# A change to a kernel

A Trainium2 kernel in raw Bass. Each change is traced through the code before it is run; then its result is given, and at the end why.

## The inputs

The reference program's inputs, by name, type and shape:

~~~text
L0_attn_hidden_states: float32 [2, 1024, 256]
L0_attn_Wx: float32 [128, 256]
L0_attn_bx: float32 [128]
L0_attn_Wz: float32 [512, 256]
L0_attn_bz: float32 [512]
L0_attn_conv_w: float32 [512, 1, 4]
L0_attn_conv_b: float32 [512]
L0_attn_WB: float32 [128, 256]
L0_attn_WC: float32 [512, 256]
L0_attn_Wdt_down: float32 [128, 256]
L0_attn_Wdt: float32 [512, 128]
L0_attn_bdt: float32 [512]
L0_attn_A_log: float32 [512, 16]
L0_attn_D: float32 [512]
L0_attn_Wout: float32 [256, 512]
L0_attn_bout: float32 [256]
L0_ffn_gate_kernel: float32 [256, 8]
L0_ffn_w0_kernel: float32 [8, 256, 512]
L0_ffn_w1_kernel: float32 [8, 256, 512]
L0_ffn_wo_kernel: float32 [8, 512, 256]
L0_c: float32 [2, 256]
L0_wmod: float32 [256, 1536]
~~~

## The kernel

This version passes the check below. Parts that the changes do not touch are left out, as marked.

~~~python
import itertools
from contextlib import ExitStack
import numpy as np
import concourse.bass as bass
from concourse import mybir
F32 = mybir.dt.float32
BF16 = mybir.dt.bfloat16
U32 = mybir.dt.uint32
I32 = mybir.dt.int32
ALU = mybir.AluOpType
ACT = mybir.ActivationFunctionType
AX = mybir.AxisListType
P = 128
NB = 2
L = 1024
DM = 256
DIN = 512
DXB = 128
DS = 16
DC = 4
NE = 8
MLP = 512
T = NB * L
NT = T // P
NTB = L // P
KD = DM // P
CH = DIN // P
HF = 512
BLK = P // DS
NG = NB * CH
GS = NG * DS
HC = P // DS
HB = P // (DIN // DXB) // DS
PARTS = 3
KM = MLP // P
LAG = 4
RC = 4
HR = 4
PR = 2
SHARED = (2, 6, 10, 14)
OWN = DS - len(SHARED)
NS = (2 * T - NE) // P + NE
EPS = 1e-5
XW = DM + 5
BX, CB, BDT, DD, BZ, CW, AL = 0, CH, 2 * CH, 3 * CH, 4 * CH, 5 * CH, 5 * CH + CH * DC
NCOL = AL + DIN // BLK
CI8, CIS, CYW, CTRI = P, P + NE, P + NE + NS, P + NE + NS + 2 * P - BLK
SPAIRS = (NS - 3) // 2
RT = T + P
XR = NE * RT + 8 * P
NQ = 4
TQ = NT // NQ
NX = NS - NE
assert NS % 2 and NS - T * 2 // P <= 8
def adaln_mamba_moe(nc, x, cols, rows, consts, sels, cT, wmod, wx, wz, wB, wC, wdd, wdt, wout, gate, w0, w1, wo, out):
    ctx = ExitStack()
    with ctx:
        def sb(name, shape, dt=F32):
            return ctx.enter_context(nc.sbuf_tensor(name, shape, dt))
        def sem(name):
            return ctx.enter_context(nc.semaphore(name))
        xs_dram = nc.dram_tensor("expert_in_scratch", (XR, XW), F32, kind="Internal").ap()
        rows_dram = nc.dram_tensor("mod_rows_scratch", (NB, 4 * DM), F32, kind="Internal").ap()
        B_dram = nc.dram_tensor("B_parts_scratch", (NG, PARTS, 32, L), BF16, kind="Internal").ap()
        A_dram = nc.dram_tensor("A_scratch", (DIN, DS), F32, kind="Internal").ap()
        C_dram = nc.dram_tensor("C_scratch", (NB * DIN, L), F32, kind="Internal").ap()
        du_dram = nc.dram_tensor("du_scratch", (NG, P, L), F32, kind="Internal").ap()
        PS = ctx.enter_context(nc.psum_tensor("PS", [P, 8, HF], F32))
        x_tok = sb("x_tok", [P, NT, DM])
        hT = sb("hT", [P, KD, T])
        uT = sb("uT", [P, NB * CH, L])
# ... lines 72 to 106 left out
        Y = sb("Y", [P, NB * CH * L])
        POOL = 2 * NE * KD * MLP + NT * XW
        pool = sb("pool", [P, POOL])
        def carve(area, size):
            at = [0]
            def take(n, dt=F32):
                words = n if dt is not BF16 else n // 2
                a = area[:, at[0]:at[0] + words]
                at[0] += words
                assert at[0] <= size, at[0]
                return a if dt is F32 else a.bitcast(dt)
            return take
# ... lines 119 to 150 left out
        szT = Y[:, :].rearrange("p (g n) -> p g n", n=L)
# ... lines 152 to 214 left out
        B_hi, B_rest, B_mid, B_lo = (sem(n) for n in ("B_hi", "B_rest", "B_mid", "B_lo"))
        B_out, C_out = sem("B_out"), [sem("C_out0"), sem("C_out1")]
        c_over, passed = sem("c_over"), sem("passed")
        sel_done, stk_free = sem("sel_done"), sem("stk_free")
        stk_in, crep_in = [sem("stk_in0"), sem("stk_in1")], [sem(f"crep_in{h}") for h in range(RC)]
        brep_mm, exp_done, dbu_done, ud_done = sem("brep_mm"), sem("exp_done"), sem("dbu_done"), sem("ud_done")
        spread_in, shared_done = sem("spread_in"), sem("shared_done")
        scan_done, prod_done, ysum_done, yev_done = sem("scan_done"), sem("prod_done"), sem("ysum_done"), sem("yev_done")
        d_done, zero_rows, xs_zeroed, z_mm, sz_done = (sem(n) for n in ("d_done", "zero_rows", "xs_zeroed", "z_mm", "sz_done"))
        folded, gated, bout_done = (sem(n) for n in ("folded", "gated", "bout_done"))
        regated = sem("regated")
        o_mm, x2_step, stat2_done, aggr2_done, rstd2_done, centred = (
            sem(n) for n in ("o_mm", "x2_step", "stat2_done", "aggr2_done", "rstd2_done", "centred"))
        h2_rows, h2_mm, h2_done, g_mm = (sem(n) for n in ("h2_rows", "h2_mm", "h2_done", "g_mm"))
        route_step, gap_done, ex_done, max_done, index_done, picked, rank_mm, rank_read, count_mm = (
            sem(n) for n in ("route_step", "gap_done", "ex_done", "max_done", "index_done", "picked", "rank_mm", "rank_read", "count_mm"))
        w01_in, wo_in, sent, xg_in = sem("w01_in"), sem("wo_in"), [sem(f"sent{q}") for q in range(NQ)], [sem("xg_in0"), sem("xg_in1")]
        xT_mm, xT_done, h0_mm, h01_mm, sil_done, inter_done = (sem(n) for n in ("xT_mm", "xT_done", "h0_mm", "h01_mm", "sil_done", "inter_done"))
        iT_mm, iT_done, oe_mm, yo_done = (sem(n) for n in ("iT_mm", "iT_done", "oe_mm", "yo_done"))
# ... lines 234 to 238 left out
        def o_bank(t):
            return (4, 5)[t] if t < 2 else (t - 2) % 4
        def by_place(rows):
            return rows.rearrange("(h b) n -> b h n", h=HC)
        def owned_to(k):
            return k - shared_to(k)
        def shared_to(k):
            return sum(j < k for j in SHARED)
        def pair(bank):
            return PS[:, bank:bank + 2, :].rearrange("p a n -> p (a n)")
        x_dram = x.rearrange("(t p) n -> p t n", p=P)
# ... lines 250 to 252 left out
        def _(sp):
            wmod_rows = wmod.rearrange("(k p) n -> p k n", p=P)
            def x_rows(q):
                sp.dma_start(x_tok[:, 4 * q:4 * q + 4, :], x_dram[:, 4 * q:4 * q + 4, :]).then_inc(x_in[q], 16)
# ... lines 257 to 285 left out
            sp.dma_start(grow[:, :, :, :].rearrange("p b i n -> p (b i n)"),
                         rows_dram.rearrange("b n -> (b n)").unsqueeze(0).broadcast_to([P, NB * 4 * DM])).then_inc(grow_in, 16)
            def C_to_dram(b, c):
                sp.wait_ge(C_copied, b * CH + c + 2)
                sp.dma_start(C_dram[b * DIN + c * P:b * DIN + c * P + P, :], C_st[:, c % 2, :]).then_inc(C_out[c % 2], 16)
            def taps_of(c):
                for k in range(DC):
                    sp.dma_start(taps[P // DC * k:P // DC * (k + 1), c % 2, :],
                                 x_pad[P // CH * c:P // CH * (c + 1), k:k + L]).then_inc(taps_in[c % 2], 16)
            def du_to_dram(g):
                sp.wait_ge(du_made, g + 1)
                sp.dma_start(du_dram[g], du_st[g % 2]).then_inc(du_out[g % 2], 16)
# ... lines 298 to 313 left out
            def B_of(g2, r):
                sp.dma_start(stk[0:PARTS * 32, r, :],
                             B_dram[bass.ds(g2 * 2 + r, 1)].rearrange("g a i n -> (g a i) n")).then_inc(stk_in[r], 16)
            def du_of(g2, r):
                sp.dma_start(du[:, r, :], du_dram[bass.ds(g2 * 2 + r, 1)].rearrange("g p n -> (g p) n")).then_inc(du_in[r], 16)
            sp.wait_ge(z_mm, 1)
            sp.wait_ge(B_out, 16 * CH * (1 + NB))
# ... lines 321 to 329 left out
            def emptied(n):
                first = n * RT if n < NE else NE * RT + (n - NE) * P
                sp.dma_start(xs_dram[first:first + P, :], zrow[:, :]).then_inc(xs_zeroed, 16)
            sp.sem_inc(prod_done, RC)
            def w0_of(e):
                sp.wait_ge(exp_done, DS * (e + 1))
                sp.dma_start(w0_sb[:, e], w0[e].rearrange("(k p) n -> p k n", p=P)).then_inc(w01_in, 16)
            def C_of(g2, last):
                for r in range(2):
                    for k in range(DS):
# ... lines 340 to 342 left out
                        sp.dma_start(crep[k % RC],
                                     C_dram.rearrange("(h s) n -> h s n", s=DS)[bass.ds((g2 * 2 + r) * HC, HC), k, :]
                                     .unsqueeze(0).broadcast_to([DS, HC, L])).then_inc(crep_in[k % RC], 16)
                        if last and k % 2:
                            emptied(r * NE + k // 2)
# ... lines 348 to 357 left out
            sp.wait_ge(z_mm, CH)
            with sp.Fori(0, NG // 2 - 1) as g2:
                C_of(g2, False)
            C_of(NG // 2 - 1, True)
            sp.wait_ge(ysum_done, RC + NG * DS)
            w0_of(NG - 2)
            w0_of(NG - 1)
            for e in range(NE):
                sp.dma_start(w1_sb[:, e], w1[e].rearrange("(k p) n -> p k n", p=P)).then_inc(w01_in, 16)
            sp.wait_ge(gated, NG)
            for e in range(NE):
                sp.dma_start(wo_sb[:, e], wo[e].rearrange("(k p) n -> p k n", p=P)).then_inc(wo_in, 16)
            for q in range(NQ):
                tiles = slice(TQ * q, TQ * q + TQ)
                sp.wait_ge(x2_step, TQ * q + TQ)
                sp.dma_start(out_dram[:, tiles, :], x_tok[:, tiles, :]).then_inc(x2_out, 16)
            def rows_in(first, r):
                sp.dma_start(xg[:, r, :], xs_dram[bass.ds(first, P), :]).then_inc(xg_in[r], 16)
            sp.wait_ge(o_mm, NT)
            sp.wait_ge(ready_known, 1)
# ... lines 378 to 390 left out
            def row_of(slot):
                return sp.value_load(rtab[0:1, bass.ds(slot, 1)], min_val=0, max_val=XR - P)
# ... lines 393 to 403 left out
        def _(pe):
# ... lines 405 to 442 left out
                def project(bank, k_chunks, w, rhs, done):
                    for half in range(2):
                        for k in range(k_chunks):
                            m = pe.matmul(PS[:, bank + half, :], w(k), rhs(k, half), start=k == 0, stop=k == k_chunks - 1)
                    m.then_inc(done, 1)
                def h_cols(k, half):
                    return hT[:, k, bass.ds(b * L + half * HF, HF)]
                def x_of():
                    pe.wait_ge(h_done, NB * 4)
                    pe.wait_ge(u_done, b * CH + 2)
                    project(2, KD, lambda k: wx_sb[:, k, :], h_cols, x_mm)
                def conv(c):
                    pe.wait_ge(taps_in[c % 2], b * (64 * CH // 2) + (16 + 64 * (c // 2 + 1)))
                    pe.wait_ge(u_done, b * CH + (c + 1))
                    if c == 1:
                        pe.wait_ge(xpad_done, b + 1)
                    project(2 * (c % 2), 1, lambda k: w_conv[:, c, :],
                            lambda k, half: taps[:, c % 2, HF * half:HF * half + HF], conv_mm)
                def dd_of():
                    pe.wait_ge(dt_free, b * CH + 1)
                    project(4, KD, lambda k: wdd_sb[:, k, :], h_cols, six_mm)
                def B_of():
                    pe.wait_ge(C_copied, b * CH + 1)
                    project(6, KD, lambda k: wB_sb[:, k, :], h_cols, six_mm)
                def dt_of(c):
                    pe.wait_ge(dt_free, b * CH + (c + 1))
                    if c == 0:
                        pe.wait_ge(placed_w, 1)
                    project(4, 1, lambda k: wdt_sb[:, P * c:P * c + P],
                            lambda k, half: dtd[:, HF * half:HF * half + HF], dt_mm)
                def C_of(c):
                    if c == 0:
                        pe.wait_ge(wC_in, 16)
                        pe.wait_ge(six_copied, b * 2 + 2)
                    else:
                        pe.wait_ge(C_copied, b * CH + (c + 1))
                    project(6, KD, lambda k: wC_sb[:, k, P * c:P * c + P], h_cols, C_mm)
# ... lines 480 to 499 left out
            def z_of(n, bank):
                b, c = n // CH, n % CH
                pe.wait_ge(sz_done, n + 1)
                project(bank, KD, lambda k: wz_sb[:, k, P * c:P * c + P],
                        lambda k, half: hT[:, k, b * L + half * HF:b * L + half * HF + HF], z_mm)
# ... lines 505 to 526 left out
            def back(g2, r, k):
                if k == 0:
                    pe.wait_ge(yev_done, g2 * 2 + (r + 1))
                    pe.wait_ge(ud_done, g2 * 2 + (r + 1))
                    for half in range(2):
                        pe.matmul(PS[:, 6 + half, :], ident[:, :],
                                  uT[:, bass.ds(g2 * 2 + r, 1), HF * half:HF * half + HF].rearrange("p c n -> p (c n)"),
                                  start=True, stop=False)
                pe.wait_ge(prod_done, g2 * (2 * DS) + (r * DS + k + 1 + RC))
                for half in range(2):
                    m = pe.matmul(PS[:, 6 + half, :], ident[:, :], prod[:, k % PR, HF * half:HF * half + HF],
                                  start=False, stop=k == DS - 1)
                m.then_inc(ysum_done, 1)
            def outward_y(t):
                b, at = t // NTB, t % NTB * P
                if t == 0:
                    pe.wait_ge(folded, 2)
                    pe.wait_ge(gated, CH)
                    pe.wait_ge(dbu_done, 1 + NG * OWN)
                    pe.wait_ge(spread_in, NG * len(SHARED))
                if t in (2, 4):
                    pe.wait_ge(scan_done, 2 + NG * DS - (t == 2))
                if t == NTB:
                    pe.wait_ge(gated, CH * NB)
                if t >= 6:
                    pe.wait_ge(x2_step, t - 3)
                for k in range(CH):
                    m = pe.matmul(PS[:, o_bank(t), 0:DM], uT[:, b * CH + k, at:at + P], (wout0, wout_sb)[b][:, k, :],
                                  start=k == 0, stop=k == CH - 1)
                m.then_inc(o_mm, 1)
            def blocks_of(g2, last):
                for r in range(2):
                    for k in range(DS):
# ... lines 560 to 581 left out
            def turn_h2(t):
                pe.wait_ge(h2_rows, t + 1)
                if t >= 2:
                    pe.wait_ge(h2_done, t - 1)
                for k in range(KD):
                    m = pe.transpose(PS[:, 4 + t % 2, P * k:P * k + P], h2row[:, t, P * k:P * k + P], ident[:, :])
                m.then_inc(h2_mm, 1)
            def logits(t):
                q, i = t // TQ, t % TQ
                pe.wait_ge(h2_done, t + 1)
                if q >= 2 and i == 0:
                    pe.wait_ge(rank_read, q - 1)
                for k in range(KD):
                    m = pe.matmul(PS[:, 6 + q % 2, NE * i:NE * i + NE], h2s[:, t % 2, k, :], gate_sb[:, k, :],
                                  start=k == 0, stop=k == KD - 1)
                m.then_inc(g_mm, 1)
            def ranks(q):
                pe.wait_ge(picked, q + 1)
                for i in range(TQ + (q in (NQ // 2 - 1, NQ - 1))):
                    to = PS[:, 6 + q % 2, P + NE * i:P + NE * i + NE]
                    parts = [(ones, ohs[:, TQ * q + j, :]) for j in range(i)]
                    if q:
                        parts.append((ones, sums[:, q, :]))
                    if i < TQ:
                        parts.append((tri, ohs[:, TQ * q + i, :]))
                    for n, (w, rhs) in enumerate(parts):
                        m = pe.matmul(to, w, rhs, start=n == 0, stop=n == len(parts) - 1)
                m.then_inc(rank_mm, 1)
            def scored(q):
                first = TQ * q
                turn_h2(first)
                for t in range(first + 1, first + TQ):
                    turn_h2(t)
                    logits(t - 1)
                logits(first + TQ - 1)
# ... lines 617 to 630 left out
            def turn(s2, r):
                pe.wait_ge(xg_in[r], s2 * 16 + 16)
                pe.wait_ge(xT_done, s2 * 2 + (r + 1))
                for k in range(KD):
                    m = pe.transpose(PS[:, 0, P * k:P * k + P], xg[:, r, P * k:P * k + P], ident[:, :])
                m.then_inc(xT_mm, 1)
            def expert_of(s2, r):
                return pe.value_load(etab[0:1, bass.ds(s2 * 2 + r, 1)], min_val=0, max_val=NE - 1)
            def hidden(s2, r, e=None):
                if e is None:
                    e = expert_of(s2, r)
                pe.wait_ge(xT_done, s2 * 2 + (r + 2))
                pe.wait_ge(inter_done, s2 * 2 + (r + 1))
                for bank, w, ready in ((2 + 2 * r, w0_sb, h0_mm), (3 + 2 * r, w1_sb, h01_mm)):
                    for k in range(KD):
                        m = pe.matmul(PS[:, bank, :], xgT[:, r, k, :],
                                      w[:, bass.ds(e, 1), k, :].rearrange("p e n -> p (e n)"), start=k == 0, stop=k == KD - 1)
                    m.then_inc(ready, 1)
            def turn_inter(s2, r):
                pe.wait_ge(inter_done, s2 * 2 + (r + 3))
                pe.wait_ge(iT_done, s2 * 2 + (r + 1))
                for k in range(KM):
                    m = pe.transpose(PS[:, 1, P * k:P * k + P], inter[:, r, P * k:P * k + P], ident[:, :])
                m.then_inc(iT_mm, 1)
            def outward(s2, r):
                e = expert_of(s2, r)
                pe.wait_ge(iT_done, s2 * 2 + (r + 2))
                pe.wait_ge(yo_done, s2 * 2 + (r + 1))
                for k in range(KM):
                    m = pe.matmul(PS[:, 6 + r, 0:DM], intT[:, r, k, :],
                                  wo_sb[:, bass.ds(e, 1), k, :].rearrange("p e n -> p (e n)"), start=k == 0, stop=k == KM - 1)
                m.then_inc(oe_mm, 1)
# ... lines 663 to 689 left out
        def _(act):
# ... lines 691 to 703 left out
            for c in range(CH):
                act.dma_start(bx_rows[HB * DS * c:HB * DS * c + HB * DS, :],
                              cols[:, BX + c:BX + c + 1].rearrange("(h i s) n -> h i s n", h=HB, s=DS)[:, 0],
                              allow_slow_non_contiguous=True).then_inc(bx_in, 16)
            act.wait_ge(w_conv_mm, 1)
            act.activation(w_conv, PS[:, 2, :].rearrange("p (c m) -> p c m", c=CH), ACT.Copy).then_inc(w_conv_done, 1)
            act.wait_ge(mod_step, 2)
            def decay_rates():
                act.wait_ge(acol_in, 16 * CH)
                for n in range(NB):
                    act.activation(negA[:, n, :], acol[:, :, :].rearrange("p c s -> p (c s)"), ACT.Exp).then_inc(col_done, 1)
            def place_columns(dst, src):
                act.activation(dst.rearrange("p (t b h) -> p t b h", b=DS, h=HC),
                               src.rearrange("p (t h b) -> p t b h", b=DS, h=HC), ACT.Copy).then_inc(placed_w, 1)
            for b in range(NB):
                if b:
# ... lines 720 to 731 left out
            with act.Fori(0, NB) as b:
                def padded():
                    act.wait_ge(x_mm, b + 1)
                    for r in range(2):
                        act.wait_ge(taps_in[r], b * (64 * CH // 2) + 16)
                    act.activation(x_pad[:, DC - 1:DC - 1 + L], pair(2), ACT.Identity, bias=bx_rows[:, :]).then_inc(xpad_done, 1)
                def silu_u(c):
                    act.wait_ge(conv_mm, b * CH + (c + 3))
                    act.activation(uT[:, bass.ds(b * CH + c, 1), :], pair(2 * (c % 2)).unsqueeze(1), ACT.Silu,
                                   bias=col[:, CB + c:CB + c + 1]).then_inc(u_done, 1)
                def softplus_in(c):
                    act.wait_ge(dt_mm, b * CH + (c + 1))
                    act.wait_ge(sp_min, b * CH + (c + 1))
                    act.activation(spa[:, c % 2, :], pair(4), ACT.Abs, bias=bdt2[:, c:c + 1]).then_inc(sp_abs, 1)
                    act.activation(delta[:, bass.ds(b * CH + c, 1), :], pair(4).unsqueeze(1),
                                   ACT.Relu, bias=bdt2[:, c:c + 1]).then_inc(dt_free, 1)
                    act.wait_ge(sp_abs, b * CH + (c + 1))
                    act.activation(spa[:, c % 2, :], spa[:, c % 2, :], ACT.Exp, scale=-1.0).then_inc(sp_exp, 1)
                def ln_w(c):
                    act.wait_ge(sp_w, b * CH + (c + 1))
                    act.activation(spl[:, c % 2, :], spw[:, c % 2, :], ACT.Ln).then_inc(sp_ln, 1)
                act.wait_ge(six_mm, b * 2 + 1)
                act.activation(dtd, pair(4), ACT.Copy).then_inc(six_copied, 1)
                padded()
                softplus_in(0)
                act.wait_ge(six_copied, b * 2 + 2)
                act.activation(B_parts[:, 0, :], B_st, ACT.Copy).then_inc(B_hi, 1)
                softplus_in(1)
                act.wait_ge(B_rest, b + 1)
                act.activation(B_parts[:, 1, :], B_st, ACT.Copy).then_inc(B_mid, 1)
                ln_w(0)
                ln_w(1)
# ... lines 764 to 773 left out
            def spread_rows():
                act.wait_ge(sels_in, 16)
                for j in range(HB):
                    act.activation(sel[0:PARTS * 32].rearrange("p s (b j q) -> p j s b q", j=HB, b=DS)[:, j],
                                   state_rows[0:PARTS * 32, DS * j:DS * j + DS].unsqueeze(2).unsqueeze(3)
                                   .broadcast_to([PARTS * 32, DS, DS, HC // HB]), ACT.Copy).then_inc(sel_done, 1)
            for n in range(NG - 2):
                act.wait_ge(z_mm, n + 1)
                act.activation(szT[:, n, :], pair(2 * (n % 2)), ACT.Silu, bias=col[:, BZ + n % CH:BZ + n % CH + 1]).then_inc(sz_done, 1)
                if n == 1:
                    spread_rows()
# ... lines 785 to 791 left out
            def decays(g2, r, k):
                n = r * DS + k
                act.wait_ge(scan_done, g2 * (2 * DS) + (n + 1))
                act.activation(pair(2 * (k % 2)).unsqueeze(1),
                               delta[:, bass.ds(g2 * 2 + r, 1), :], ACT.Exp,
                               scale=decay[:, bass.ds(g2 * (2 * DS) + n, 1)]).then_inc(exp_done, 1)
            def spread_B(g2, r, k):
                act.wait_ge(brep_mm, g2 * (2 * DS) + (r * DS + k + 1))
                act.activation(spread[:, :], pair(4), ACT.Copy).then_inc(spread_in, 1)
            def leave(g2, r):
                act.wait_ge(ysum_done, g2 * (2 * DS) + ((r + 1) * DS + RC))
                act.sem_inc(passed, 1)
                act.activation(uT[:, bass.ds(g2 * 2 + r, 1), :], pair(6).unsqueeze(1),
                               ACT.Copy).then_inc(yev_done, 1)
            def skip(g2, r):
                chunk = uT[:, bass.ds(g2 * 2 + r, 1), :]
                act.activation(chunk, chunk, ACT.Copy, scale=Dcol[:, bass.ds(g2 * 2 + r, 1)]).then_inc(ud_done, 1)
            def keep_z(n):
                act.wait_ge(z_mm, n + 1)
                if n == NG - 1:
                    act.wait_ge(du_out[1], 16 * (NG // 2))
                act.activation(szT[:, n, :], pair(6), ACT.Identity, bias=col[:, BZ + n % CH:BZ + n % CH + 1]).then_inc(sz_done, 1)
            def late_silu():
                act.wait_ge(sz_done, 2 + NG)
                act.activation(szT[:, NG - 2:NG, :], szT[:, NG - 2:NG, :], ACT.Silu).then_inc(sz_done, 1)
            def decays_of(g2, first):
                for r in range(2):
                    for k in range(DS):
                        decays(g2, r, k)
                        if first and r == 0 and k == 0:
                            keep_z(NG - 2)
                        if first and r == 0 and k == LAG - 1:
                            keep_z(NG - 1)
                        if first and r == 1 and k == DS // 2:
                            late_silu()
                        if k == 1:
                            skip(g2, r)
                        if k + 1 in SHARED:
                            spread_B(g2, r, k + 1)
                        if k == LAG - 1 and not (first and r == 0):
                            leave(g2 - (1 - r), 1 - r)
            decays_of(0, True)
            with act.Fori(1, NG // 2) as g2:
                decays_of(g2, False)
            leave(NG // 2 - 1, 1)
            def take_h2(t):
                act.wait_ge(h2_mm, t + 1)
                if t >= 2:
                    act.wait_ge(g_mm, t - 1)
                act.activation(h2s[:, t % 2], PS[:, 4 + t % 2, 0:DM].rearrange("p (k n) -> p k n", k=KD), ACT.Copy).then_inc(h2_done, 1)
            def gap_exp(q):
                tiles = slice(TQ * q, TQ * q + TQ)
                act.wait_ge(gap_done, q + 1)
                act.activation(w12[:, 1, tiles], w12[:, 0, tiles], ACT.Exp).then_inc(ex_done, 1)
# ... lines 846 to 849 left out
            def take_rows(s2, r):
                act.wait_ge(xT_mm, s2 * 2 + (r + 1))
                act.wait_ge(h01_mm, s2 * 2 + (r + 1))
                act.activation(xgT[:, r], PS[:, 0, 0:DM].rearrange("p (k n) -> p k n", k=KD),
                               ACT.Copy).then_inc(xT_done, 1)
            def silu_h(s2, r):
                act.wait_ge(h0_mm, s2 * 2 + (r + 1))
                act.wait_ge(inter_done, s2 * 2 + (r + 1))
                act.activation(sil[:, r, :], PS[:, 2 + 2 * r, :], ACT.Silu).then_inc(sil_done, 1)
# ... lines 859 to 862 left out
            def tail(e):
                first = act.value_load(tail_row[0:1, e:e + 1], min_val=0, max_val=XR - P)
                act.dma_start(xs_dram[bass.ds(first, P), :], zrow[:, :]).then_inc(tails_out, 16)
            act.wait_ge(tails_known, 1)
            for s2 in range(2):
# ... lines 868 to 880 left out
        def _(dve):
            dve.wait_ge(ident_by_in, 16)
            dve.tensor_reduce(heads, ident_by.rearrange("p (h i s) -> p h s i", h=HB, s=DS), AX.X, ALU.add).then_inc(heads_done, 1)
            def measured_x(q):
                dve.wait_ge(x_in[q], 16)
                for t in range(4 * q, 4 * q + 4):
                    dve.bn_stats(stat[:, t, :], x_tok[:, t, :]).then_inc(stat_done, 1)
            def gathered_x(b):
                for t in range(NTB * b, NTB * b + NTB):
                    dve.wait_ge(stat_done, t + 1)
                    dve.bn_aggr(mv[:, t, :], stat[:, t, :]).then_inc(aggr_done, 1)
            def normal_x(b):
                dve.wait_ge(rstd_done, b * 2 + 2)
                for j in range(2):
                    if b:
                        dve.wait_ge(turned, (b - 1) * 2 + (j + 1))
                    for t in range(4):
                        at = b * NTB + (4 * j + t)
                        dve.tensor_scalar(xn[:, j, t, :], x_tok[:, at, :], mv[:, at, 0:1],
                                          rstd[:, at:at + 1], ALU.subtract, ALU.mult).then_inc(xn_done, 1)
# ... lines 901 to 903 left out
            dve.tensor_tensor(conv_by.rearrange("p c (k r) -> p (c k) r", k=DC),
                              heads.rearrange("p h s -> p (h s)").unsqueeze(1).broadcast_to([P, CH * DC, HB * DS]),
                              col[:, CW:CW + CH * DC].unsqueeze(2).broadcast_to([P, CH * DC, HB * DS]), ALU.mult).then_inc(conv_by_done, 1)
            measured_x(1)
            gathered_x(0)
# ... lines 909 to 948 left out
            with dve.Fori(0, NB) as b:
                def one_plus(c):
                    dve.wait_ge(sp_exp, b * CH + (c + 1))
                    dve.tensor_scalar(spw[:, c % 2, :], spa[:, c % 2, :], 1.0, None, ALU.add).then_inc(sp_w, 1)
                def rounding(c):
                    dve.wait_ge(sp_ln, b * CH + (c + 1))
                    dve.scalar_tensor_tensor(spw[:, c % 2, :], spw[:, c % 2, :], -1.0, spa[:, c % 2, :],
                                             ALU.add, ALU.subtract).then_inc(sp_k, 1)
                def delta_of(c):
                    dve.wait_ge(sp_k, b * CH + (c + 1))
                    dve.tensor_tensor(spl[:, c % 2, :], spl[:, c % 2, :], spw[:, c % 2, :], ALU.subtract).then_inc(sp_sub, 1)
                    dve.wait_ge(sp_sub, b * CH + (c + 1))
                    dve.tensor_tensor(spl[:, c % 2, :], spl[:, c % 2, :], spa[:, c % 2, :], ALU.min).then_inc(sp_min, 1)
                    dve.wait_ge(sp_min, b * CH + (c + 3))
                    dve.wait_ge(dt_free, b * CH + (c + 2))
                    chunk = delta[:, bass.ds(b * CH + c, 1), :]
                    dve.tensor_tensor(chunk, spl[:, c % 2:c % 2 + 1, :], chunk, ALU.add).then_inc(delta_done, 1)
                def copy_C(c):
                    dve.wait_ge(C_mm, b * CH + (c + 1))
                    dve.wait_ge(C_out[c % 2], b * 32 + 16 * (c // 2 + 1))
                    dve.tensor_copy(C_st[:, c % 2, :], pair(6)).then_inc(C_copied, 1)
                one_plus(0)
                dve.wait_ge(six_mm, b * 2 + 2)
                dve.wait_ge(B_out, (b + 1) * (16 * CH))
                dve.tensor_copy(B_st, pair(6)).then_inc(six_copied, 1)
                dve.wait_ge(B_hi, b + 1)
                dve.tensor_tensor(B_st, B_st, B_parts[:, 0, :], ALU.subtract).then_inc(B_rest, 1)
# ... lines 976 to 994 left out
            ga = [grow[:, b, 0, :].unsqueeze(1) for b in range(NB)]
            dve.tensor_tensor(wout0[:, :, :], wout_sb[:, :, :], ga[0].broadcast_to([P, CH, DM]), ALU.mult).then_inc(folded, 1)
            dve.wait_ge(folded, 1)
            dve.tensor_tensor(wout_sb[:, :, :], wout_sb[:, :, :], ga[1].broadcast_to([P, CH, DM]), ALU.mult).then_inc(folded, 1)
            dve.wait_ge(folded, 2)
            for b in range(NB):
                mine = x_tok[:, NTB * b:NTB * b + NTB, :]
                dve.tensor_tensor(grow[:, b, 0, :], grow[:, b, 0, :], row, ALU.mult).then_inc(bout_done, 1)
                dve.wait_ge(bout_done, 2 * b + 1)
                dve.tensor_tensor(mine, mine, ga[b].broadcast_to([P, NTB, DM]), ALU.add).then_inc(bout_done, 1)
            def drive(g2, r, k):
                n = r * DS + k
                if k == 0:
                    dve.wait_ge(du_in[r], g2 * 16 + 16)
                dve.wait_ge(brep_mm, g2 * (2 * DS) + (n + 1))
                dve.wait_ge(scan_done, g2 * (2 * DS) + n)
                dve.tensor_tensor(dbu_of[owned_to(k) % 3], pair(4), du[:, r, :], ALU.mult).then_inc(dbu_done, 1)
            def scan(g2, r, k):
                n = r * DS + k
                dve.wait_ge(exp_done, g2 * (2 * DS) + (n + 1))
                if k in SHARED:
                    driven = spread[:, :]
                    dve.wait_ge(shared_done, g2 * (2 * len(SHARED)) + (r * len(SHARED) + shared_to(k) + 1))
                else:
                    driven = dbu_of[owned_to(k) % 3]
                    dve.wait_ge(dbu_done, g2 * (2 * OWN) + (r * OWN + owned_to(k) + 2))
                dve.wait_ge(prod_done, g2 * (2 * DS) + (n + RC - HR + 1))
                dve.tensor_tensor_scan(hst[:, k % HR, :], pair(2 * (k % 2)), driven, 0.0,
                                       ALU.mult, ALU.add).then_inc(scan_done, 1)
            def driven_of(g2, last):
                for r in range(2):
                    for k in range(1, DS):
                        if k not in SHARED:
                            drive(g2, r, k)
                        scan(g2, r, k - 1)
                    if r == 0 or not last:
                        drive(g2 + r, 1 - r, 0)
                    scan(g2, r, DS - 1)
            drive(0, 0, 0)
            with dve.Fori(0, NG // 2 - 1) as g2:
                driven_of(g2, False)
            driven_of(NG // 2 - 1, True)
            route = [0]
            def step(ins):
                ins.then_inc(route_step, 1)
                route[0] += 1
            def settled():
                dve.wait_ge(route_step, route[0])
            def route_tables():
                dve.wait_ge(prod_done, RC + NG * DS)
                step(dve.tensor_copy(tri, tri_f[:, :]))
                step(dve.memset(ones, 1.0))
                step(dve.memset(onef, 1.0))
                step(dve.tensor_scalar(e_rows, iota8[:, :], float(RT), None, ALU.mult))
                step(dve.tensor_copy(ef[:, 0:NE], iota8[:, :]))
                step(dve.tensor_copy(etab[:, 0:NE], iota8[:, :]))
            def added_y(t):
                dve.wait_ge(o_mm, t + 1)
                dve.tensor_tensor(x_tok[:, t, :], PS[:, o_bank(t), 0:DM], x_tok[:, t, :], ALU.add).then_inc(x2_step, 1)
            def measured(t):
                dve.wait_ge(x2_step, t + 1)
                dve.bn_stats(stat[:, t, :], x_tok[:, t, :]).then_inc(stat2_done, 1)
            def gathered(t):
                dve.wait_ge(stat2_done, t + 1)
                dve.bn_aggr(mv[:, t, :], stat[:, t, :]).then_inc(aggr2_done, 1)
            def centre(t):
                if t >= TQ:
                    dve.wait_ge(h2_rows, t - TQ + 1)
                dve.wait_ge(aggr2_done, t + 1)
                dve.scalar_tensor_tensor(x2n[:, t % TQ, :], x_tok[:, t, :], mv[:, t, 0:1], grow[:, t // NTB, 2, :],
                                         ALU.subtract, ALU.mult).then_inc(centred, 1)
            def h2_of(t):
                dve.wait_ge(centred, t + 1)
                dve.wait_ge(rstd2_done, 2 * (t // TQ) + 2)
                dve.scalar_tensor_tensor(h2row[:, t, 0:DM], x2n[:, t % TQ, :], rstd[:, t:t + 1], grow[:, t // NTB, 3, :],
                                         ALU.mult, ALU.add).then_inc(h2_rows, 1)
# ... lines 1071 to 1097 left out
            def weights(q):
                tiles = slice(TQ * q, TQ * q + TQ)
                dve.wait_ge(ex_done, q + 1)
                step(dve.tensor_scalar(w12[:, 2, tiles], w12[:, 1, tiles], 1.0, None, ALU.add))
                step(dve.tensor_copy(h2row[:, tiles, DM + 2], idx2[:, q, 0, :]))
                settled()
                step(dve.reciprocal(w12[:, 2, tiles], w12[:, 2, tiles]))
                settled()
                step(dve.tensor_tensor(h2row[:, tiles, DM + 4], w12[:, 1, tiles], w12[:, 2, tiles], ALU.mult))
                settled()
                step(dve.tensor_tensor(h2row[:, tiles, DM + 3], w12[:, 2, tiles], h2row[:, tiles, DM + 4], ALU.subtract))
# ... lines 1109 to 1118 left out
                settled()
                step(dve.tensor_copy(posu[:, :, tiles], posf[:, q]))
                settled()
                dve.sem_inc(placed, 1)
                if q == NQ // 2 - 1:
                    step(dve.tensor_scalar(late, PS[:, 6 + q % 2, P + TQ * NE:P + TQ * NE + NE], float(P), 1.0,
                                           ALU.is_lt, ALU.add))
                    settled()
                    dve.tensor_copy(ready[:, :], late).then_inc(ready_known, 1)
            def gate_y(c):
                dve.wait_ge(yev_done, 1 + c + 1)
                dve.tensor_tensor(uT[:, c, :], uT[:, c, :], szT[:, c, :], ALU.mult).then_inc(gated, 1)
            def residual(q):
                first = TQ * q
                added_y(first)
                for t in range(first + 1, first + TQ):
                    added_y(t)
                    measured(t - 1)
                measured(first + TQ - 1)
                for t in range(first, first + TQ):
                    gathered(t)
            def normal_h2(q):
                for t in range(TQ * q, TQ * q + TQ):
                    centre(t)
                if q == 0:
                    dve.wait_ge(ysum_done, RC + NG * DS)
                for t in range(TQ * q, TQ * q + TQ):
                    h2_of(t)
            residual(0)
            route_tables()
            normal_h2(0)
            gate_y(NG - 1)
            for t in (TQ, TQ + 1):
                added_y(t)
            for t in (TQ, TQ + 1):
                measured(t)
            pick(0)
            weights(0)
            place_of(0)
            added_y(TQ + 2)
            added_y(TQ + 3)
# ... lines 1160 to 1199 left out
            def gate_h(s2, r):
                dve.wait_ge(sil_done, s2 * 2 + (r + 1))
                dve.wait_ge(h01_mm, s2 * 2 + (r + 3))
                dve.wait_ge(iT_mm, s2 * 2 + (r + 1))
                dve.tensor_tensor(inter[:, r, :], sil[:, r, :], PS[:, 3 + 2 * r, :], ALU.mult).then_inc(inter_done, 1)
            def take_inter(s2, r):
                dve.wait_ge(iT_mm, s2 * 2 + (r + 3))
                dve.wait_ge(oe_mm, s2 * 2 + (r + 1))
                dve.tensor_copy(intT[:, r].rearrange("p k n -> p (k n)"), PS[:, 1, :]).then_inc(iT_done, 1)
            def noted_of(s2, r):
                slot = bass.ds(s2 * 2 + r, 1)
                dve.wait_ge(xg_in[r], s2 * 16 + 16)
                dve.tensor_scalar(wsel[:, slot], xg[:, r, DM + 2:DM + 3], ef[:, slot], xg[:, r, DM + 3:DM + 4],
                                  ALU.is_equal, ALU.mult).then_inc(meta_done, 1)
                dve.tensor_copy(btab[:, slot], xg[:, r, DM + 1:DM + 2]).then_inc(meta_done, 1)
                dve.tensor_scalar(ptab[:, slot], xg[:, r, DM:DM + 1], -1.0, float(T), ALU.mult, ALU.add).then_inc(meta_done, 1)
                dve.wait_ge(meta_done, s2 * 8 + (4 * r + 1))
                dve.tensor_tensor(wtab[:, slot], wsel[:, slot], xg[:, r, DM + 4:DM + 5], ALU.add).then_inc(meta_done, 1)
            def leave(s2, r):
                slot = bass.ds(s2 * 2 + r, 1)
                dve.wait_ge(meta_done, s2 * 8 + 4 * (r + 1))
                dve.wait_ge(yo_done, s2 * 2 + (r + 1))
                dve.scalar_tensor_tensor(gsel[:, r, :], grow[:, 1, 1, :], btab[:, slot], grow[:, 0, 1, :],
                                         ALU.mult, ALU.add).then_inc(gsel_done, 1)
                dve.wait_ge(gsel_done, s2 * 2 + (r + 1))
                dve.wait_ge(oe_mm, s2 * 2 + (r + 3))
                dve.wait_ge(yo_free, s2 * 2 + (r + 1))
                dve.scalar_tensor_tensor(yo[:, r, :], PS[:, 6 + r, 0:DM], wtab[:, slot], gsel[:, r, :],
                                         ALU.mult, ALU.mult).then_inc(yo_done, 1)
# ... lines 1229 to 1252 left out
        def _(gp):
# ... lines 1254 to 1261 left out
            for g in range(NG):
# ... lines 1263 to 1266 left out
                if g >= 2:
                    gp.wait_ge(du_out[g % 2], 16 * (g // 2))
                gp.tensor_tensor(du_st[g % 2], delta[:, g, :], uT[:, g, :], ALU.mult).then_inc(du_made, 1)
            def weigh(g2, r, k):
                n = r * DS + k
                gp.wait_ge(scan_done, g2 * (2 * DS) + (n + 3))
                gp.wait_ge(crep_in[k % RC], g2 * (2 * DS // RC * 16) + (n // RC + 1) * 16)
                gp.wait_ge(ysum_done, g2 * (2 * DS) + (n + RC - PR + 1))
                gp.tensor_tensor(prod[:, k % PR, :], hst[:, k % HR, :], crep[k % RC], ALU.mult).then_inc(prod_done, 1)
            def gate_y(g2, r):
                chunk = bass.ds(g2 * 2 + r, 1)
                gp.wait_ge(yev_done, g2 * 2 + (r + 2))
                gp.sem_inc(passed, 1)
                gp.tensor_tensor(uT[:, chunk, :], uT[:, chunk, :], szT[:, chunk, :], ALU.mult).then_inc(gated, 1)
            def weighed_of(g2, first):
                for r in range(2):
                    for k in range(DS):
                        if k + 2 in SHARED:
                            share(g2, r, k + 2)
                        weigh(g2, r, k)
                        if k == RC + 2 and not (first and r == 0):
                            gate_y(g2 - (1 - r), 1 - r)
            def share(g2, r, k):
                gp.wait_ge(du_in[r], g2 * 16 + 16)
                gp.wait_ge(spread_in, g2 * (2 * len(SHARED)) + (r * len(SHARED) + shared_to(k) + 1))
                gp.tensor_tensor(spread[:, :], spread[:, :], du[:, r, :], ALU.mult).then_inc(shared_done, 1)
            gp.sem_inc(ysum_done, RC)
            weighed_of(0, True)
            with gp.Fori(1, NG // 2) as g2:
                weighed_of(g2, False)
            def rstd_of(q):
                tiles = slice(TQ * q, TQ * q + TQ)
                gp.wait_ge(aggr2_done, TQ * q + TQ)
                gp.tensor_scalar(rstd[:, tiles], mv[:, tiles, 1], EPS, None, ALU.add).then_inc(rstd2_done, 1)
                gp.wait_ge(rstd2_done, 2 * q + 1)
                gp.tensor_tensor(rstd[:, tiles], rstd[:, tiles], nhalf[:, tiles], ALU.pow).then_inc(rstd2_done, 1)
            def send(q, part):
                for t, i in list(itertools.product(range(TQ * q, TQ * q + TQ), range(2)))[part]:
                    gp.indirect_dma_start(out=xs_dram, out_offset=bass.IndirectOffsetOnAxis(ap=posu[:, i, t:t + 1], axis=0),
                                          in_=h2row[:, t, :], in_offset=None).then_inc(sent[q], 16)
            rstd_of(0)
            gp.wait_ge(ysum_done, RC + NG * DS)
            gp.memset(h2row[:, 0:NTB, DM + 1], 0.0)
            gp.memset(h2row[:, NTB:NT, DM + 1], 1.0).then_inc(noted, 1)
# ... lines 1311 to 1340 left out
def kernel(**inputs):
# ... lines 1342 to 1347 left out
    def by_channel(v):
        v = v.reshape(CH, P, -1)
        return v.transpose(1, 0, 2).reshape(P, -1)
    def repeated(v):
        v = v.reshape(DXB // DS, 1, DS, -1)
        return _np.broadcast_to(v, (DXB // DS, DIN // DXB, DS, v.shape[-1])).reshape(DIN, -1)
# ... lines 1354 to 1376 left out
    for name, v in arrays.items():
        v = _np.ascontiguousarray(v)
        feeds[f"in_{name}"] = v
        args.append(nc.dram_tensor(f"in_{name}", v.shape, _mybir.dt.from_np(v.dtype), kind="ExternalInput").ap())
    args.append(nc.dram_tensor("out", (T, DM), _mybir.dt.float32, kind="ExternalOutput").ap())
# ... lines 1382 to 1385 left out
~~~

## The check

Each version is built for the chip and then run in the instruction-level simulator with its race detector on. The run must end, and the outputs must be finite and agree with the reference within bounds. A version can fail by a data race, a semaphore race, a deadlock, NaN or inf, wrong values, a read of memory that it has not written, or a refusal by the build. The simulator fills memory that was never written with NaN and refuses most reads of bytes that still belong to an earlier tile.

## Change 1, to the kernel above

~~~diff
--- before.py
+++ after.py
@@ -221,7 +221,7 @@
         spread_in, shared_done = sem("spread_in"), sem("shared_done")
         scan_done, prod_done, ysum_done, yev_done = sem("scan_done"), sem("prod_done"), sem("ysum_done"), sem("yev_done")
         d_done, zero_rows, xs_zeroed, z_mm, sz_done = (sem(n) for n in ("d_done", "zero_rows", "xs_zeroed", "z_mm", "sz_done"))
-        folded, gated, bout_done = (sem(n) for n in ("folded", "gated", "bout_done"))
+        folded, bout_done = (sem(n) for n in ("folded", "bout_done"))
         regated = sem("regated")
         o_mm, x2_step, stat2_done, aggr2_done, rstd2_done, centred = (
             sem(n) for n in ("o_mm", "x2_step", "stat2_done", "aggr2_done", "rstd2_done", "centred"))
@@ -364,7 +364,7 @@
             w0_of(NG - 1)
             for e in range(NE):
                 sp.dma_start(w1_sb[:, e], w1[e].rearrange("(k p) n -> p k n", p=P)).then_inc(w01_in, 16)
-            sp.wait_ge(gated, NG)
+            sp.wait_ge(yev_done, 1 + NG)
             for e in range(NE):
                 sp.dma_start(wo_sb[:, e], wo[e].rearrange("(k p) n -> p k n", p=P)).then_inc(wo_in, 16)
             for q in range(NQ):
@@ -541,13 +541,13 @@
                 b, at = t // NTB, t % NTB * P
                 if t == 0:
                     pe.wait_ge(folded, 2)
-                    pe.wait_ge(gated, CH)
+                    pe.wait_ge(yev_done, 1 + CH)
                     pe.wait_ge(dbu_done, 1 + NG * OWN)
                     pe.wait_ge(spread_in, NG * len(SHARED))
                 if t in (2, 4):
                     pe.wait_ge(scan_done, 2 + NG * DS - (t == 2))
                 if t == NTB:
-                    pe.wait_ge(gated, CH * NB)
+                    pe.wait_ge(yev_done, 1 + CH * NB)
                 if t >= 6:
                     pe.wait_ge(x2_step, t - 3)
                 for k in range(CH):
@@ -589,6 +589,8 @@
             def logits(t):
                 q, i = t // TQ, t % TQ
                 pe.wait_ge(h2_done, t + 1)
+                if t == 0:
+                    pe.wait_ge(yev_done, 1 + NG)
                 if q >= 2 and i == 0:
                     pe.wait_ge(rank_read, q - 1)
                 for k in range(KD):
@@ -798,11 +800,6 @@
             def spread_B(g2, r, k):
                 act.wait_ge(brep_mm, g2 * (2 * DS) + (r * DS + k + 1))
                 act.activation(spread[:, :], pair(4), ACT.Copy).then_inc(spread_in, 1)
-            def leave(g2, r):
-                act.wait_ge(ysum_done, g2 * (2 * DS) + ((r + 1) * DS + RC))
-                act.sem_inc(passed, 1)
-                act.activation(uT[:, bass.ds(g2 * 2 + r, 1), :], pair(6).unsqueeze(1),
-                               ACT.Copy).then_inc(yev_done, 1)
             def skip(g2, r):
                 chunk = uT[:, bass.ds(g2 * 2 + r, 1), :]
                 act.activation(chunk, chunk, ACT.Copy, scale=Dcol[:, bass.ds(g2 * 2 + r, 1)]).then_inc(ud_done, 1)
@@ -828,12 +825,9 @@
                             skip(g2, r)
                         if k + 1 in SHARED:
                             spread_B(g2, r, k + 1)
-                        if k == LAG - 1 and not (first and r == 0):
-                            leave(g2 - (1 - r), 1 - r)
             decays_of(0, True)
             with act.Fori(1, NG // 2) as g2:
                 decays_of(g2, False)
-            leave(NG // 2 - 1, 1)
             def take_h2(t):
                 act.wait_ge(h2_mm, t + 1)
                 if t >= 2:
@@ -1021,19 +1015,26 @@
                 dve.wait_ge(prod_done, g2 * (2 * DS) + (n + RC - HR + 1))
                 dve.tensor_tensor_scan(hst[:, k % HR, :], pair(2 * (k % 2)), driven, 0.0,
                                        ALU.mult, ALU.add).then_inc(scan_done, 1)
-            def driven_of(g2, last):
+            def leave(g2, r):
+                chunk = bass.ds(g2 * 2 + r, 1)
+                dve.wait_ge(ysum_done, g2 * (2 * DS) + ((r + 1) * DS + RC))
+                dve.tensor_tensor(uT[:, chunk, :], pair(6).unsqueeze(1), szT[:, chunk, :], ALU.mult).then_inc(yev_done, 1)
+            def driven_of(g2, first, last):
                 for r in range(2):
                     for k in range(1, DS):
                         if k not in SHARED:
                             drive(g2, r, k)
+                        if k == LAG and not (first and r == 0):
+                            leave(g2 - (1 - r), 1 - r)
                         scan(g2, r, k - 1)
                     if r == 0 or not last:
                         drive(g2 + r, 1 - r, 0)
                     scan(g2, r, DS - 1)
             drive(0, 0, 0)
-            with dve.Fori(0, NG // 2 - 1) as g2:
-                driven_of(g2, False)
-            driven_of(NG // 2 - 1, True)
+            driven_of(0, True, False)
+            with dve.Fori(1, NG // 2 - 1) as g2:
+                driven_of(g2, False, False)
+            driven_of(NG // 2 - 1, False, True)
             route = [0]
             def step(ins):
                 ins.then_inc(route_step, 1)
@@ -1125,9 +1126,8 @@
                                            ALU.is_lt, ALU.add))
                     settled()
                     dve.tensor_copy(ready[:, :], late).then_inc(ready_known, 1)
-            def gate_y(c):
-                dve.wait_ge(yev_done, 1 + c + 1)
-                dve.tensor_tensor(uT[:, c, :], uT[:, c, :], szT[:, c, :], ALU.mult).then_inc(gated, 1)
+            def leave_last():
+                leave(NG // 2 - 1, 1)
             def residual(q):
                 first = TQ * q
                 added_y(first)
@@ -1147,7 +1147,7 @@
             residual(0)
             route_tables()
             normal_h2(0)
-            gate_y(NG - 1)
+            leave_last()
             for t in (TQ, TQ + 1):
                 added_y(t)
             for t in (TQ, TQ + 1):
@@ -1273,27 +1273,19 @@
                 gp.wait_ge(crep_in[k % RC], g2 * (2 * DS // RC * 16) + (n // RC + 1) * 16)
                 gp.wait_ge(ysum_done, g2 * (2 * DS) + (n + RC - PR + 1))
                 gp.tensor_tensor(prod[:, k % PR, :], hst[:, k % HR, :], crep[k % RC], ALU.mult).then_inc(prod_done, 1)
-            def gate_y(g2, r):
-                chunk = bass.ds(g2 * 2 + r, 1)
-                gp.wait_ge(yev_done, g2 * 2 + (r + 2))
-                gp.sem_inc(passed, 1)
-                gp.tensor_tensor(uT[:, chunk, :], uT[:, chunk, :], szT[:, chunk, :], ALU.mult).then_inc(gated, 1)
-            def weighed_of(g2, first):
+            def weighed_of(g2):
                 for r in range(2):
                     for k in range(DS):
                         if k + 2 in SHARED:
                             share(g2, r, k + 2)
                         weigh(g2, r, k)
-                        if k == RC + 2 and not (first and r == 0):
-                            gate_y(g2 - (1 - r), 1 - r)
             def share(g2, r, k):
                 gp.wait_ge(du_in[r], g2 * 16 + 16)
                 gp.wait_ge(spread_in, g2 * (2 * len(SHARED)) + (r * len(SHARED) + shared_to(k) + 1))
                 gp.tensor_tensor(spread[:, :], spread[:, :], du[:, r, :], ALU.mult).then_inc(shared_done, 1)
             gp.sem_inc(ysum_done, RC)
-            weighed_of(0, True)
-            with gp.Fori(1, NG // 2) as g2:
-                weighed_of(g2, False)
+            with gp.Fori(0, NG // 2) as g2:
+                weighed_of(g2)
             def rstd_of(q):
                 tiles = slice(TQ * q, TQ * q + TQ)
                 gp.wait_ge(aggr2_done, TQ * q + TQ)
~~~

### Trace

1. The diff, in order:
- Semaphores: `gated` is dropped; `yev_done` takes its place.
- SP: the wait before the `wo_sb` DMAs becomes `yev_done >= 1 + NG` = 9.
- PE `outward_y`: the waits become `yev_done >= 5` at t=0 and `>= 9` at t=8.
- PE `logits`: at t=0 an added `yev_done >= 9`.
- ACT: `leave` (banks 6 and 7 copied to uT) and its calls go, with a `passed` increment.
- DVE: a new `leave` reads banks 6/7 and szT, writes uT and increments `yev_done`. It is called at k == LAG in `driven_of`, which gains `first`; trip 0 is peeled.
- DVE tail: `gate_y(NG - 1)` becomes `leave_last()`.
- GpSimd: `gate_y` and its `passed` increment go; the loop becomes `Fori(0, 4)`.

2. Counts of `yev_done`. `back` at g=0 waits for 1, and the old last gate waited for `1 + c + 1`, so a count of 1 exists before the first leave; its source is left out. New leaves: `driven_of(0, True, False)` gives r=1 only, `leave(0, 0)`, chunk 0. In `Fori(1, 3)`, g2=1 gives `leave(0,1)` and `leave(1,0)`, chunks 1 and 2; g2=2 gives 3 and 4. `driven_of(3, False, True)` gives 5 and 6, and `leave_last` gives 7. That is eight increments, final value 9. All changed waits (5, 9, 9, 9) are reachable and each names the right chunks: 5 means chunks 0-3, which are `uT[:, b * CH + k]` for b=0.

3. Wait inside `leave`. `ysum_done >= g2*32 + (r+1)*16 + 4`. GpSimd primes it with RC=4. Chunk 0: 20, i.e. 16 `back` steps. Chunk 1 (g2=0, r=1): 36. Chunk 7: 96+32+4 = 132, which is all. So the accumulation group is closed before DVE reads it.

4. Can PE overwrite banks 6/7 early? `back` of chunk g at k=0 waits `yev_done >= g+1`: chunk 1 waits for 2, set by leave 0. Within the scan this closes. Afterwards, `logits` writes `6 + q % 2`. Formerly ACT's last leave preceded `take_h2` on ACT, so `h2_done` covered it. Now the read is on DVE, and `h2_done` says nothing of it. The added `if t == 0: pe.wait_ge(yev_done, 1 + NG)` covers bank 6, and PE's program order covers bank 7 at q=1. Closed.

5. The uT accesses. ACT `skip` writes chunk g and increments `ud_done`; PE waits for it in `back`, reads uT there, then increments `ysum_done`; DVE waits for that and writes. The chain orders both write-after-write and write-after-read. GpSimd's earlier `du_st` product reads uT for every g before its `weighed_of`, whose `prod_done` feeds `back`, hence `ysum_done`. Readers in `outward_y` wait on `yev_done`. Closed.

6. Does DVE see szT written? Chunks 0-5 come from ACT's loop before `decays`; z_of(7) waits `sz_done >= 8`, so PE also saw them before any later `back`. Chunks 6 and 7 get `late_silu` in `decays_of(0)`, r=1, k=8. `leave` for chunk 6 runs in `driven_of(3)` after DVE has met `exp_done` values that ACT raises long after that silu; the Trainium skill gives ACT as strict FIFO. Closed. The end of szT: it is Y, 8192 words, exactly the size of wo (8*4*256), so `wo_sb` may lie there. SP's wait for 9 comes after all eight szT reads.

7. Is there a cycle in the steady state? In chunk g DVE runs drive 1, scan 0, scan 1 (k=2 is shared), drive 3, scan 2, drive 4, leave(g-1), scan 3. The leave needs `back(g-1, 15)`, which needs `prod` 15 of g-1: `weigh` waits `scan_done >= n + 3`, primed with 2, so scan 15 of g-1, already issued. `weigh` also waits `ysum_done >= n + 3`, i.e. back 13 of g-1. None depends on the leave.
Scan 2 of g needs `shared_done`: ACT `spread_B(g, 2)` comes after decays 1, which wait for scan -1 of g; GpSimd's `share(g, 2)` comes before `weigh(g, 0)`. It also needs `prod` 14 of g-1. All come before the leave.
After the leave, `weigh(g, 2)` needs `back(g, 0)`, which needs the leave; scan 3 needs `prod` 15 of g-1 only. No cycle here.

8. One PE order matters: drive 4 needs `brep_mm` for k=4. If PE queued `back(g, 0)` ahead of the fill for k=4, PE would wait on leave(g-1), DVE on the fill, and both would stop. `blocks_of` and `front` are left out, so this cannot be settled. LAG = 4 fits the order fill k, then back k-4: back 15 of g-1 follows fill 3, and fill 4 precedes back 0. ACT's old leave sat after decays k=3, which fits the same reading. Nothing printed shows the opposite order.

9. Cycle in the tail? DVE: `residual(0)` needs `o_mm` 1-4. `outward_y(0)` needs `yev_done` 5 and all drives and spreads; t=2 wants `scan_done` 129 and t=4 wants 130, reached after the last scan. None wants leave 7. `normal_h2(0)` needs `rstd2_done` from GpSimd and `ysum_done` 132. Then `leave_last`. On PE, `outward_y(7)` wants `x2_step` 4, met by then; `outward_y(8)` wants `yev_done` 9, and `x2_step` 5 from `added_y(4)`, issued just after the leave. `logits(0)` wants 9; DVE reaches `pick(0)`, which needs logits, only later. SP's wait is met too. Closed.

10. Waits lost with the removed blocks. ACT no longer waits on `ysum_done`. Its `skip(g)` touches only chunk g, which no leave has touched before. `keep_z(NG - 1)` waits `du_out[1] >= 64`, so du 7 exists before skips 1-7. `spread_B(k)` follows decays k-1, which wait for scan k-3, past the previous shared read at k-4. `take_h2` writes h2s after `h2_mm`, which follows `h2_rows`, which DVE raises after `ysum_done` 132. GpSimd's memset of `h2row` keeps its own `ysum_done` wait. ACT and GpSimd raise `passed` no more; no printed line waits on it.

11. Operands. The new `tensor_tensor` has one PSUM input, `pair(6).unsqueeze(1)` of [P,1,1024], and one SBUF input of the same shape. The Trainium skill's PSUM page allows a VectorE instruction one PSUM tensor input. `drive` already spans two banks this way. The output is fp32 in SBUF. The value is (sum) * szT, as before, without the copy. `bass.ds(0, 1)` with plain numbers occurs already in ACT's peeled trip.

12. DVE neighbours: scan writes `hst` and drive writes `dbu_of`; neither overlaps uT, and no later printed DVE line reads uT. The `yev_done` increments are all on DVE after the first.

13. Weighing: the riskiest new access is DVE's read of banks 6/7 against PE's next writes; `pe.wait_ge(yev_done, g2 * 2 + (r + 1))` and the new wait in `logits` close it. The remaining doubt is the unseen PE order of step 8, a deadlock if reversed. The forecast is a pass.

Verdict before the run: it passes the check (chance of passing: 83 in 100).

### Result

The version passed the check. It also gave the right result on a Trainium2 chip.

## Why change 1 passed

A near version failed with a data race:

~~~text
PsumBankConflict: PSUM bank conflict (core 0): PE WRITE(PS) and the earlier DVE READ(PS) both use PSUM bank 6, partitions 0-31, and nothing orders them: the earlier instruction is DVE instruction #388 and engine PE is only synchronized with DVE instructions through #385.
Prior Instruction I-4278 : DVE TensorTensor wait:S[ysum_done]>=132 out=[dt.float32@uT_set+7168:[[8192, 128], [1, 1024]]] in=[dt.float32@PS_set+3072:[[4096, 128], [1, 1024]], dt.float32@Y_set+7168:[[8192, 128], [1, 1024]]] op=AluOpType.mult  update:S[yev_done]++1
[cut]
~~~

From that version to this one:

~~~diff
--- before.py
+++ after.py
@@ -590,4 +590,6 @@
                 q, i = t // TQ, t % TQ
                 pe.wait_ge(h2_done, t + 1)
+                if t == 0:
+                    pe.wait_ge(yev_done, 1 + NG)
                 if q >= 2 and i == 0:
                     pe.wait_ge(rank_read, q - 1)
~~~

The weakest place is PSUM banks 6 and 7 after the scan. The last `leave` now runs on DVE and reads `pair(6)`, while PE goes on to write `6 + q % 2` in `logits`. Before the change the last `leave` stood on ACT ahead of `take_h2`, so `h2_done` carried that order to PE through ACT's in-order queue. On DVE it comes after `normal_h2(0)`, so `h2_rows`, and hence `h2_done`, can be met before it.

The added `pe.wait_ge(yev_done, 1 + NG)` at t == 0 restores the order. The eight leaves bring the count, already 1, to 9, and the last of them is `leave_last`. Later PE writes to either bank follow in program order.

The near version lacks that wait and its run stops there. DVE instruction #388 waits for `ysum_done` 132, reads PS at +3072 (6 × 512) and writes uT at +7168 (7 × 1024), so it is the leave of chunk 7. The PE write is not named; it is likely `logits(0)`. PE reaches only #385, likely `h2_of(1)`, which `turn_h2(1)` waits for.

The rule comes from the message and the PSUM page of the Trainium skill: a TensorE write and a VectorE read of one bank and quadrant must be ordered.

The passing version also gave the right result on the chip.

The trace in hindsight. The forecast was right. Step 4 decided it: it saw that the old order came from ACT and that `h2_done` "says nothing of it" once the read is on DVE, and it named the wait whose absence the near version shows.

Recounted: eight increments on top of 1 give 9; the last leave waits for 96 + 32 + 4 = 132; Y holds 8192 words, as in the message.

Step 8 rested on `blocks_of` and `front`, which are left out, and step 2 on an unseen first `yev_done` count. The pass settles the feared deadlock of step 8: the run ended, so PE's order does not close that cycle.

To carry over. When a PSUM read moves to another engine, look for every later TensorE write to the same bank that was ordered only through the old engine's queue, and check that PE is now ordered after the moved read before it, as here by a wait on the semaphore which that read raises, at the first such write.
